# A change to a kernel

A Trainium2 kernel in raw Bass. Each change is traced through the code before it is run; then its result is given, and at the end why.

## The inputs

The reference program's inputs, by name, type and shape:

~~~text
L0_attn_X: float32 [2, 1024, 128]
L0_attn_Wq: float32 [8, 8]
L0_attn_Wk: float32 [8, 8]
L0_attn_Wv: float32 [8, 8]
L0_attn_Wo: float32 [128, 128]
L0_attn_bo: float32 [128]
L0_ffn_w_gate: float32 [128, 8]
L0_ffn_b_gate: float32 [8]
L0_ffn_W1: float32 [8, 128, 512]
L0_ffn_b1: float32 [8, 512]
L0_ffn_W2: float32 [8, 512, 128]
L0_ffn_b2: float32 [8, 128]
L1_attn_W_attn: float32 [128, 384]
L1_attn_b_attn: float32 [384]
L1_attn_W_proj: float32 [128, 128]
L1_attn_b_proj: float32 [128]
L1_attn_bias_table: float32 [32, 16]
L1_ffn_W_gate: float32 [128, 8]
L1_ffn_b_gate: float32 [8]
L1_ffn_W1: float32 [8, 128, 128]
L1_ffn_b1: float32 [8, 128]
L1_ffn_W2: float32 [8, 128, 128]
L1_ffn_b2: float32 [8, 128]
L2_attn_Wq: float32 [128, 128]
L2_attn_bq: float32 [128]
L2_attn_Wk: float32 [128, 128]
L2_attn_bk: float32 [128]
L2_attn_Wv: float32 [128, 128]
L2_attn_bv: float32 [128]
L2_attn_Wo: float32 [128, 128]
L2_attn_bo: float32 [128]
L2_ffn_w_gate: float32 [352, 128]
L2_ffn_w_up: float32 [352, 128]
L2_ffn_w_down: float32 [128, 352]
L3_attn_ln_w: float32 [128]
L3_attn_ln_b: float32 [128]
L3_attn_Wh: float32 [128, 512]
L3_attn_bh: float32 [512]
L3_attn_Wqk: float32 [128, 128]
L3_attn_bqk: float32 [128]
L3_attn_qk_w: float32 [4, 128]
L3_attn_qk_b: float32 [4, 128]
L3_attn_rel_table: float32 [32]
L3_attn_Wout: float32 [256, 128]
L3_attn_bout: float32 [128]
L3_ffn_attn_mask: bool [512, 512]
L3_ffn_Wg: float32 [128, 16]
L3_ffn_Wq: float32 [16, 128, 64]
L3_ffn_bq: float32 [16, 64]
L3_ffn_Wkv: float32 [16, 128, 128]
L3_ffn_bkv: float32 [16, 128]
L3_ffn_Wo: float32 [16, 64, 128]
L3_ffn_bo: float32 [128]
L3_ffn_ln_g: float32 [128]
L3_ffn_ln_b: float32 [128]
~~~

## The kernel

This version passes the check below. Parts that the changes do not touch are left out, as marked.

~~~python
from contextlib import ExitStack
import itertools
import numpy as np
import concourse.bass as bass
from concourse import mybir
F32 = mybir.dt.float32
BF16 = mybir.dt.bfloat16
I32 = mybir.dt.int32
ALU = mybir.AluOpType
ACT = mybir.ActivationFunctionType
AX = mybir.AxisListType
P = 128
BATCH = 2
SEQ = 1024
TOK = BATCH * SEQ
NT = TOK // P
BT = SEQ // P
# ... lines 18 to 20 left out
CHUNKS = 4
CT = NT // CHUNKS
# ... lines 23 to 29 left out
QUAD0, OTHERS, ALL_ROWS = slice(0, QUAD * HD), slice(QUAD * HD, P), slice(0, P)
# ... lines 31 to 39 left out
NB = (TOK + EXPERTS * (P - 1)) // P
# ... lines 41 to 63 left out
class Order:
    def __init__(self, nc, ctx, eng, name):
        self.eng, self.sem, self.n, self.base = eng, nc.alloc_semaphore(name), 0, None
    def done(self, ins):
        self.n += 1
        ins.then_inc(self.sem, 1)
    def settle(self):
        if self.base is None:
            self.eng.wait_ge(self.sem, self.n)
        else:
            self.eng.wait_ge(self.sem, self.base + self.n)
# ... lines 75 to 86 left out
def front_phase(nc, S, name, layer, xn, loads=None):
    with nc.cleanup_on_exit(), ExitStack() as ctx:
        sb = lambda n, s, d=F32: ctx.enter_context(nc.sbuf_tensor(f"{name}_{n}", s, d))
        sem = lambda n: nc.alloc_semaphore(f"{name}_{n}")
# ... lines 91 to 95 left out
        std = sb("std", [P, NT])
        rstd = sb("rstd", [P, NT])
        eps = sb("eps", [P, 1])
        rest = sb("rest", [P, 3, W])
        parts = S.parts
        v = S.vo[:, 1:, :].rearrange("p q s -> p (q s)").rearrange("p (b h t c) -> p b h t c", b=BATCH, h=HEADS, t=BT)
        tp = ctx.enter_context(nc.psum_tensor(f"{name}_tp", [P, 2, 512], F32))
        ps = ctx.enter_context(nc.psum_tensor(f"{name}_ps", [P, 3, 512], F32))
        pv = ctx.enter_context(nc.psum_tensor(f"{name}_pv", [P, 2, 512], F32))
        gp = ctx.enter_context(nc.psum_tensor(f"{name}_gp", [P, 512], F32))
# ... lines 106 to 115 stand in the diff
            pick = router(S)["pick"]
            mx = sb("mx", [P, 5, NT])
            total = sb("total", [P, P])
            picks = pick.rearrange("p t e -> p (t e)")
        block = ctx.enter_context(nc.Block())
        @block.tensor
        def _(pe):
            if first:
                pe.wait_ge(weights_loaded, 32)
                pe.wait_ge(scaled, 1)
                pe.wait_ge(gate_loaded, 48)
            for c in range(CHUNKS + 1):
                if c < CHUNKS:
# ... lines 129 to 133 left out
                    last.then_inc(turned, 1)
# ... lines 135 to 155 left out
                last.then_inc(gated, 1)
            if first:
                pe.wait_ge(picked, 1)
                nc.tensor.matmul(tp[:, 0, 0:P], picks, S.ranks[:, P:2 * P], start=True, stop=True
                                 ).then_inc(totalled, 1)
                nc.tensor.matmul(tp[:, 1, 0:P], S.ranks[:, 0:P], picks, start=True, stop=False)
                pe.wait_ge(total_kept, 1)
                nc.tensor.matmul(tp[:, 1, 0:P], total[:], S.ranks[:, 2 * P:3 * P], start=False, stop=True)
                nc.tensor.matmul(gp[:, 0:E], total[:], S.ranks[:, 3 * P:3 * P + E], start=True, stop=True
                                 ).then_inc(ranked, 1)
        @block.scalar
        def _(act):
# ... lines 168 to 185 left out
            for c in range(CHUNKS + 1):
                if c < CHUNKS:
                    act.wait_ge(turned, c + 1)
# ... lines 189 to 208 left out
            if first:
                act.wait_ge(shifted, 1)
                nc.scalar.activation(expo[:], logit[:], ACT.Exp).then_inc(exped, 1)
                act.wait_ge(totalled, 1)
                nc.scalar.copy(total[:], tp[:, 0, 0:P]).then_inc(total_kept, 1)
        @block.vector
        def _(dve):
            own = Order(nc, ctx, dve, f"{name}_dve")
            nc.vector.memset(eps[:], LN_EPS).then_inc(eps_set, 1)
            if first:
                for i in range(2):
                    own.done(nc.vector.memset(S.wfp[352 - 2 * P:P, (3 * i + 2) * P:(3 * i + 3) * P], 0.0))
                for q in range(6, NQUAD + 1):
                    nc.vector.memset(S.vo[:, q, :], 0.0).then_inc(v_cleared, 1)
# ... lines 223 to 228 stand in the diff
                for t in range(CT * c, CT * (c + 1)):
                    last = nc.vector.bn_aggr(mv[:, t, :], stats[:, t, :])
                last.then_inc(var_ready, 1)
            def normalise(c):
                dve.wait_ge(std_ready, c + 1)
                own.step(nc.vector.reciprocal(rstd[:, CT * c:CT * (c + 1)], std[:, CT * c:CT * (c + 1)]))
                for t in range(CT * c, CT * (c + 1)):
                    nc.vector.tensor_scalar(xn[:, t, 0:P], S.x[:, t, :], mv[:, t, 0:1], rstd[:, t:t + 1],
                                            ALU.subtract, ALU.mult).then_inc(xn_ready, 1)
            def divide(j):
# ... lines 239 to 252 left out
            def values(k):
                if k == 0:
                    dve.wait_ge(v_filled, 1)
# ... lines 256 to 264 left out
            def route():
# ... lines 266 to 271 left out
                dve.wait_ge(gated, CHUNKS)
# ... lines 273 to 275 left out
                nc.vector.tensor_tensor(logit[:], logit[:], spread(mx[:, 0, :]), ALU.subtract).then_inc(shifted, 1)
                dve.wait_ge(exped, 1)
# ... lines 278 to 282 left out
                nc.vector.tensor_tensor(pick, tie[:], spread(mx[:, 2, :]), ALU.is_equal).then_inc(picked, 1)
                own.step(nc.vector.tensor_reduce(mx[:, 3, :], expo[:], AX.X, ALU.add))
                own.step(nc.vector.reciprocal(mx[:, 4, :], mx[:, 3, :]))
                nc.vector.tensor_tensor(xn[:, :, P], mx[:, 1, :], mx[:, 4, :], ALU.mult).then_inc(routed, 1)
                nc.vector.tensor_copy(xn[:, :, P + 1], numbers).then_inc(routed, 1)
                dve.wait_ge(ranked, 1)
                nc.vector.tensor_scalar(router(S)["count"], gp[:, 0:E], 1.0 / P, (P / 2 - 0.5) / P, ALU.mult, ALU.add
                                        ).then_inc(routed, 1)
                nc.vector.tensor_copy(router(S)["rank"], tp[:, 1, 0:P].rearrange("p (t e) -> p t e", e=E)).then_inc(routed, 1)
                dve.wait_ge(routed, 4)
# ... lines 293 to 306 left out
            else:
                dve.wait_ge(gated, CHUNKS)
                nc.vector.tensor_tensor(S.logit[:], gp[:, 0:NT * E].rearrange("p (t e) -> p t e", e=E),
                                        S.gate_b[:, 1, :].unsqueeze(1).to_broadcast([P, NT, E]), ALU.add).then_inc(routed, 1)
                dve.wait_ge(routed, 1)
            dve.wait_ge(v_done, CHUNKS)
        @block.gpsimd
        def _(pool):
            if first:
                nc.gpsimd.memset(S.vo[:, 1:6, :], 0.0).then_inc(v_cleared, 1)
                pool.wait_ge(weights_loaded, 32)
                nc.gpsimd.tensor_scalar(S.wqk[0][0], S.wqk[0][0], 1.0 / np.sqrt(P), None, ALU.mult).then_inc(scaled, 1)
                nc.gpsimd.memset(ones_row[:], 1.0).then_inc(ones_set, 1)
                pool.wait_ge(v_cleared, 4)
            nc.gpsimd.memset(v[:, :, :, :, HD:HD + 1], 1.0).then_inc(v_filled, 1)
            if first:
                pool.wait_ge(S.first_stored, 2 * 96)
                for jj in range(2):
                    for dma in load_first_pass(pool, S, False, 0, 0, jj):
                        dma.then_inc(S.first_loaded[0], 16)
        @block.sync
        def _(sp):
            if first:
                x = loads["L0_attn_X"].rearrange("b (t p) c -> p (b t) c", p=P)
                for c in range(CHUNKS):
                    sp.dma_start(S.x[:, CT * c:CT * (c + 1), :], x[:, CT * c:CT * (c + 1), :]).then_inc(x_loaded[c], 16)
                sp.wait_ge(ones_set, 1)
                for jj in range(2):
                    sp.dma_start(S.b_still[64 * jj + ROWS:64 * jj + SROWS].rearrange("r b p t -> r (b p) t"),
                                 ones_row[:].unsqueeze(1).to_broadcast([2, 4, SEQ])).then_inc(ones_loaded, 16)
# ... lines 337 to 348 left out
def router(S):
# ... lines 350 to 355 left out
    assert at <= TOK
# ... lines 357 to 359 left out
def store_split(eng, S, k, side, rows):
    W = CT * P
    to = S.stack[k // 2, rows, :, side, k % 2 * W:(k % 2 + 1) * W]
    dmas = []
    for at, n in ((0, 3), (3, 2), (5, 1)):
        part = 0 if side else (0, 3, 5).index(at)
        src = S.parts[rows, k, side, part:part + (n if side else 1), :]
        dmas.append(eng.dma_start(to[:, at:at + n, :], src.to_broadcast([rows.stop - rows.start, n, W])))
    return dmas
def load_first_pass(eng, S, causal, q, pr, jj):
    src = S.stack_heads.rearrange("(q pr jj) r (s t) -> pr jj s q r t", pr=2, jj=2, s=2)
    to = slice(64 * jj, 64 * jj + ROWS)
    buf = q % 2
    dmas = [eng.dma_start(dst[to, buf, pr, :], src[pr, jj, s, q]) for s, dst in enumerate((S.a_still, S.a_moving))]
    if causal:
        dmas.append(eng.dma_start(S.bias_a[64 * jj:64 * (jj + 1), buf, pr, :], S.hankel(q * QUAD + (2 * pr + jj), PARTS)))
    return dmas
def unit_columns(unit, causal):
    return (512 * unit[2], min(512 * (unit[2] + 1), (unit[1] + 1) * P)) if causal else (0, SEQ)
def project_tile(nc, S, layer, t, out):
    return nc.tensor.matmul(out, S.vo[:, t // BT * (HEADS // QUAD), t % BT * P:(t % BT + 1) * P], S.heads_out[:, layer, :],
                            start=True, stop=True)
def gather_sums(eng, S, q):
    i = q % (HEADS // QUAD)
    return eng.dma_start(S.sums[VW * i:VW * (i + 1), :], S.vo[HD:P:VW, q, :].rearrange("j (k c) -> j k c", c=P))
def gather_rows(eng, S, q):
    i = q % (HEADS // QUAD)
    return [eng.dma_start(S.vo[VW * j + HD * i:VW * j + HD * (i + 1), q - i, :], S.vo[VW * j:VW * j + HD, q, :])
            for j in range(QUAD)]
def store_inverses(eng, S, inverse):
    return eng.dma_start(S.inverse_dram.rearrange("(p c) -> p c", c=P), inverse[:])
def load_inverses(eng, S, inverses):
    return [eng.dma_start(inverses[VW * j:VW * (j + 1), :],
                          bass.AP(S.inverse_dram.tensor, SEQ * j, [[QUAD * SEQ, HEADS // QUAD], [0, HD], [1, SEQ]]))
            for j in range(QUAD)]
def divide_heads(nc, S, batch, inverses):
    to = S.vo[:, batch * (HEADS // QUAD), :]
    return nc.gpsimd.tensor_tensor(to, to, inverses[:], ALU.mult)
def attention_phase(nc, S, name, causal, loads=(), weights=None, sort=False):
# ... lines 399 to 402 left out
    NM, WIDE = (3, 512) if causal else (2, SEQ)
# ... lines 404 to 428 left out
    with nc.cleanup_on_exit(), ExitStack() as ctx:
        sb = lambda n, s, d=F32: ctx.enter_context(nc.sbuf_tensor(f"{name}_{n}", s, d))
        sem = lambda n: nc.alloc_semaphore(f"{name}_{n}")
# ... lines 432 to 447 left out
        inverses = sb("inverses", [P, SEQ])
        sums_loaded, rows_moved, inverted, inverse_stored, inverses_loaded, divided, biased = (
            sem(n) for n in ("sums_loaded", "rows_moved", "inverted", "inverse_stored", "inverses_loaded", "divided", "biased"))
# ... lines 451 to 456 left out
        a_loaded = [sem(f"a_loaded{pr}") for pr in range(2)]
        b_loaded = [sem(f"b_loaded{buf}") for buf in range(2)]
        rows_loaded = [sem(f"rows_loaded{pr}") for pr in range(2)]
        ident_ready, late_loaded, m_full, m_empty, combined, upper_ready, lower_ready, e_full, p_full, p_empty, acc_empty = (
            sem(n) for n in ("ident_ready", "late_loaded", "m_full", "m_empty", "combined", "upper_ready", "lower_ready",
                             "e_full", "p_full", "p_empty", "acc_empty"))
        if sort:
            E = EXPERTS
            R = router(S)
            ends_ready = sem("ends_ready")
# ... lines 467 to 475 left out
            mask16 = spare[HALF:HALF + BT, 0:SEQ].bitcast(BF16).rearrange("b (i s) -> b i s", i=2)
            masks_loaded, masks_ready, masks_stored = (sem(n) for n in ("masks_loaded", "masks_ready", "masks_stored"))
            table_loaded, rel_filled, rows_full, bias_parts, bias_stored, scaled = (
                sem(n) for n in ("table_loaded", "rel_filled", "rows_full", "bias_parts", "bias_stored", "scaled"))
            rows_cleared, expert_loaded, rows_sorted, sorted_loaded = (
                sem(n) for n in ("rows_cleared", "expert_loaded", "rows_sorted", "sorted_loaded"))
        block = ctx.enter_context(nc.Block())
        def store_others(eng):
            for k in range(CHUNKS // BATCH):
                for side in range(2):
                    for dma in store_split(eng, S, k, side, OTHERS):
                        dma.then_inc(S.stored[k], 16)
        def load_maxima(eng, q, h, jj):
            row = 64 * jj + ROWS
            return eng.dma_start(S.b_moving[row:row + 2, q % 2, h], mparts[2 * BT * jj:2 * BT * (jj + 1), h, :])
        b_src = S.stack_heads.rearrange("(q pr jj) r (s t) -> jj s q r pr t", pr=2, jj=2, s=2)
        @block.sync
        def _(sp):
# ... lines 494 to 497 left out
            def load_b(q, buf):
# ... lines 499 to 504 left out
                sp.dma_start(slot_v[:, buf].rearrange("p j t c -> p (j t c)"),
                             S.vo[:, bass.ds(q + 1, 1), :].rearrange("p o c -> p (o c)")).then_inc(b_loaded[buf], 16)
# ... lines 507 to 513 left out
            def load_masks():
                keys = lambda n: mask16[:, 0:1, :].to_broadcast([BT, n, SEQ])
                queries = lambda h: mask16[:, 1:2, 512 * h:512 * (h + 1)].to_broadcast([BT, 2, 512])
                sp.wait_ge(masks_ready, 1)
                for jj in range(2):
                    a, b = (slice(64 * jj + n, 64 * jj + n + BT) for n in (ROWS, SROWS))
                    sp.dma_start(S.a_moving[a].rearrange("r f p t -> r (f p) t"), keys(4)).then_inc(masks_stored, 16)
                    sp.dma_start(S.a_still[a].rearrange("r f p t -> r (f p) t"),
                                 mask16[:, 1:2, :].to_broadcast([BT, 4, SEQ])).then_inc(masks_stored, 16)
# ... lines 523 to 574 left out
        def _(pool):
            def load_late(part):
                for dst, src in loads[part]:
# ... lines 578 to 622 left out
            def gather(q):
                pool.wait_ge(acc_empty, 2 * q + 3)
                if q == BQ:
                    pool.wait_ge(inverted, 1)
                gather_sums(pool, S, q).then_inc(sums_loaded, 16)
                if q % BQ:
                    pool.wait_ge(sums_loaded, 16 * (q + 1))
                    for dma in gather_rows(pool, S, q):
                        dma.then_inc(rows_moved, 16)
            def divide():
                pool.wait_ge(inverted, 1)
                store_inverses(pool, S, inverse).then_inc(inverse_stored, 16)
                pool.wait_ge(inverse_stored, 16)
# ... lines 636 to 638 left out
                pool.wait_ge(rows_moved, 16 * QUAD * (BQ - 1))
                divide_heads(nc, S, 0, inverses).then_inc(divided, 1)
                pool.wait_ge(divided, 1)
            if not sort:
                store_others(pool)
                add_bias()
                for q in range(NQUAD - 1):
                    gather(q)
                    if q == 0:
                        load_late(slice(0, None))
                    if q == BQ:
                        divide()
            else:
# ... lines 652 to 656 left out
                load_late(slice(0, third))
                reach(2, 10)
                load_late(slice(third, 2 * third))
                gather(0)
                reach(3, 4)
                load_late(slice(2 * third, None))
# ... lines 663 to 693 left out
            pool.wait_ge(sums_loaded, 16 * (NQUAD - 1))
            pool.wait_ge(rows_moved, 16 * QUAD * (NQUAD - 3))
        @block.tensor
        def _(pe):
# ... lines 698 to 703 left out
            def a_use(q, use):
# ... lines 705 to 713 left out
                rows, mine = slice(64 * jj, 64 * jj + AROWS), slice(64 * jj, 64 * (jj + 1))
# ... lines 715 to 732 left out
            def scores(q, g, j, buf):
# ... lines 734 to 740 left out
                rows, mine = slice(64 * jj, 64 * jj + BROWS), slice(64 * jj, 64 * (jj + 1))
# ... lines 742 to 749 left out
                for part in range(PARTS if near else 0):
                    for c in range(2):
                        at = kt * P + HALF * c - 512 * h
                        first, end = max(at, 0), min(at + NEARBY, 512)
                        if first < end:
                            last = nc.tensor.matmul(ebank[HALF * c:HALF * (c + 1), step % NE, first:end], turn,
                                                    bias_b[mine, buf, pr, part, first - at:end - at],
                                                    start=False, stop=part == PARTS - 1)
# ... lines 758 to 824 left out
        def _(act):
# ... lines 826 to 846 left out
            def copy_out(n):
# ... lines 848 to 850 left out
                nc.scalar.copy(S.vo[:, q, 512 * h:512 * (h + 1)], acc[:]).then_inc(acc_empty, 1)
# ... lines 852 to 865 left out
        def _(dve):
# ... lines 867 to 886 left out
            def invert():
                dve.wait_ge(sums_loaded, 16 * BQ)
                nc.vector.reciprocal(inverse[:], S.sums[:]).then_inc(inverted, 1)
# ... lines 890 to 967 left out
            def quantise_weights(i):
                part = weights[:, i * blocks * FP4:(i + 1) * blocks * FP4]
                own.step(fp4_steps(nc, own, part, part, blocks, fp4_tmp))
# ... lines 971 to 982 left out
def experts_and_projection(nc, S, name):
    BETWEEN = [9, 12, 15, 18]
    YB = 6
    with nc.cleanup_on_exit(), ExitStack() as ctx:
        sb = lambda n, s, d=F32: ctx.enter_context(nc.sbuf_tensor(f"{name}_{n}", s, d))
        sem = lambda n: nc.alloc_semaphore(f"{name}_{n}")
        xT = sb("xT", [P, 2, P])
        hid = sb("hid", [P, 2, MLP, P])
        raw = sb("raw", [P, 2, P])
        y = sb("y", [P, YB, P])
        own = sb("own", [P, 3, OUT_W])
# ... lines 994 to 1010 stand in the diff
        bias2 = lambda e: piece(e, BIAS2, P)
        def bring_back(eng, quarters):
            for i in range(YB):
# ... lines 1014 to 1022 stand in the diff
            def turn(b):
                if b >= 1:
                    pe.wait_ge(x_ready, b)
                nc.tensor.transpose(tp[:, 0, 0:P], S.sorted[:, b, 0:P], S.ident[:]).then_inc(turned, 1)
            def hidden(b):
                pe.wait_ge(x_ready, b + 1)
                pe.wait_ge(w_ready, b + 1)
                at[b] = expert_of(nc, S, b, mybir.EngineType.PE)
                if b >= 2:
                    pe.wait_ge(h_done, b - 1)
# ... lines 1033 to 1035 left out
                last.then_inc(h_full, 1)
            def output(b):
                if b >= 1:
                    pe.wait_ge(raw_ready, b)
                pe.wait_ge(h_done, b + 1)
# ... lines 1041 to 1043 left out
                last.then_inc(y_full, 1)
# ... lines 1045 to 1064 left out
        def _(act):
            def relu(b):
                act.wait_ge(h_full, b + 1)
                if b >= 2:
                    act.wait_ge(y_full, b - 1)
# ... lines 1070 to 1072 left out
                last.then_inc(h_done, 1)
# ... lines 1074 to 1077 left out
            act.wait_ge(h_done, NB)
            bring_back(act, (1, 3))
        @block.vector
        def _(dve):
            nc.vector.tensor_copy(token[:], S.sorted[:, :, P + 1]).then_inc(tokens_ready, 1)
            at = {}
            def take_weights(b):
                at[b] = expert_of(nc, S, b, mybir.EngineType.DVE)
                if b >= 3:
                    dve.wait_ge(h_done, b - 2)
                nc.vector.tensor_copy(own[:, b % 3, :], piece(at[b], 0, OUT_W)).then_inc(w_ready, 1)
            def take(b):
                dve.wait_ge(turned, b + 1)
                if b >= 2:
                    dve.wait_ge(h_full, b - 1)
                nc.vector.tensor_copy(xT[:, b % 2, :], tp[:, 0, 0:P]).then_inc(x_ready, 1)
# ... lines 1094 to 1097 left out
            def result(b):
                dve.wait_ge(y_full, b + 1)
                if b >= 2:
                    dve.wait_ge(y_ready, b - 1)
                nc.vector.tensor_tensor(raw[:, b % 2, :], yp[:, 0, 0:P], bias2(at[b]), ALU.add).then_inc(raw_ready, 1)
                dve.wait_ge(raw_ready, b + 1)
                if b >= YB:
                    dve.wait_ge(sent[b % YB], 16 * (b // YB))
                nc.vector.tensor_scalar(y[:, b % YB, :], raw[:, b % 2, :], S.sorted[:, b, P:P + 1], None,
                                        ALU.mult).then_inc(y_ready, 1)
# ... lines 1108 to 1111 left out
            for b in range(NB):
                if b + 2 < NB:
                    take_weights(b + 2)
                    take(b + 2)
                if b in BETWEEN:
                    project(BETWEEN.index(b))
                result(b)
                if b == 0:
                    dve.wait_ge(sums_loaded, 16)
                    nc.vector.reciprocal(inverse[:], S.sums[:]).then_inc(inverted, 1)
# ... lines 1122 to 1132 stand in the diff
            for b in range(NB):
                pool.wait_ge(y_ready, b + 1)
                nc.gpsimd.indirect_dma_start(
                    out=S.spread_dram, out_offset=bass.IndirectOffsetOnAxis(ap=token[:, b:b + 1], axis=0),
                    in_=y[:, b % YB, :], in_offset=None).then_inc(sent[b % YB], 16)
                if b == 5:
                    pool.wait_ge(inverses_loaded, 16 * QUAD)
                    pool.wait_ge(rows_moved, 16 * QUAD)
                    divide_heads(nc, S, 1, inverses).then_inc(divided, 1)
        @block.sync
        def _(sp):
            gather_sums(sp, S, NQUAD - 1).then_inc(sums_loaded, 16)
            for dma in gather_rows(sp, S, NQUAD - 1):
                dma.then_inc(rows_moved, 16)
            sp.wait_ge(inverted, 1)
            store_inverses(sp, S, inverse).then_inc(inverse_stored, 16)
            sp.wait_ge(inverse_stored, 16)
# ... lines 1150 to 1157 stand in the diff
    NC = TOK // CH
    HB = 3
    PROJECT = [10, 13]
    E = EXPERTS
    pairs = [(c, e) for c in range(NC) for e in range(E)]
    with nc.cleanup_on_exit(), ExitStack() as ctx:
        sb = lambda n, s, d=F32: ctx.enter_context(nc.sbuf_tensor(f"{name}_{n}", s, d))
        sem = lambda n: nc.alloc_semaphore(f"{name}_{n}")
        w = S.w
        wT = sb("wT", [P, P])
        wE = sb("wE", [E, TOK])
        hid = sb("hid", [P, 2, CH])
        inverse = sb("inverse", [P, P])
        inverses = sb("inverses", [P, SEQ])
# ... lines 1172 to 1176 left out
        sums_loaded, rows_moved, inverted, inverse_stored, inverses_loaded, divided, product, projected = (
            sem(n) for n in ("sums_loaded", "rows_moved", "inverted", "inverse_stored", "inverses_loaded", "divided", "product",
# ... lines 1179 to 1188 left out
        eps_set, var_ready, std_ready, shift_ready, xn_ready, inv_ready, scaled, magic_ready, rounding, next_ready = (
            sem(n) for n in ("eps_set", "var_ready", "std_ready", "shift_ready", "xn_ready", "inv_ready", "scaled", "magic_ready",
                             "rounding", "next_ready"))
        normal = lambda c: fp4_wide(S.xn[:].rearrange("p t c -> p (t c)")[:, c * CH:(c + 1) * CH])
        (w_turned, wT_ready, w_stored, wE_loaded, h_full, h_done, y_full, b_full, b_empty,
         added) = (sem(n) for n in (
             "w_turned", "wT_ready", "w_stored", "wE_loaded", "h_full", "h_done", "y_full",
# ... lines 1196 to 1198 left out
        def _(pe):
            def hidden(i):
                c, e = pairs[i]
                if i >= HB:
                    pe.wait_ge(h_done, i - HB + 1)
                nc.tensor.matmul(hp[:, i % HB, :], w1[:, e, :], S.xnT[:, c * CH:(c + 1) * CH],
                                 start=True, stop=True).then_inc(h_full, 1)
            def output(i):
                c, e = pairs[i]
                pe.wait_ge(h_done, i + 1)
# ... lines 1209 to 1213 left out
                last.then_inc(y_full, 1)
# ... lines 1215 to 1242 left out
        def _(act):
            for i, (c, e) in enumerate(pairs):
                if i >= 2:
                    act.wait_ge(y_full, i - 1)
                act.wait_ge(h_full, i + 1)
                nc.scalar.activation(hid[:, i % 2, :], hp[:, i % HB, :], ACT.Relu, bias=b1[:, e:e + 1]
                                     ).then_inc(h_done, 1)
                if c == 0:
                    continue
                part = slice(CT * (c - 1), CT * c)
                if e == 4:
                    act.wait_ge(eps_set, 1)
                    act.wait_ge(var_ready, c)
                    nc.scalar.activation(std[:, part], mv[:, part, 1], ACT.Sqrt, bias=eps[:]).then_inc(std_ready, 1)
# ... lines 1257 to 1263 left out
        def _(pool):
# ... lines 1265 to 1269 left out
            pool.wait_ge(rows_moved, 16 * QUAD)
            divide_heads(nc, S, 1, inverses).then_inc(divided, 1)
            pool.wait_ge(divided, 1)
            for c in range(2):
# ... lines 1274 to 1282 left out
                pool.wait_ge(h_full, E * (c + 1))
# ... lines 1284 to 1288 left out
        def _(sp):
            gather_sums(sp, S, NQUAD - 1).then_inc(sums_loaded, 16)
            for dma in gather_rows(sp, S, NQUAD - 1):
                dma.then_inc(rows_moved, 16)
            sp.wait_ge(inverted, 1)
            store_inverses(sp, S, inverse).then_inc(inverse_stored, 16)
            sp.wait_ge(inverse_stored, 16)
# ... lines 1296 to 1299 left out
        def _(dve):
            dve.wait_ge(w_turned, 1)
            nc.vector.tensor_copy(wT[:], gp[:, 0:P]).then_inc(wT_ready, 1)
            dve.wait_ge(sums_loaded, 16)
            nc.vector.reciprocal(inverse[:], S.sums[:]).then_inc(inverted, 1)
# ... lines 1305 to 1308 left out
            def measure(c, e):
# ... lines 1310 to 1319 left out
                if e == 5:
                    part = slice(CT * c, CT * (c + 1))
                    dve.wait_ge(std_ready, c + 1)
                    own.step(V.reciprocal(rstd[:, part], std[:, part]))
                    V.scalar_tensor_tensor(shift[:, part], mv[:, part, 0], -1.0, rstd[:, part], ALU.mult, ALU.mult
# ... lines 1325 to 1344 left out
            for i, (c, e) in enumerate(pairs):
                dve.wait_ge(y_full, i + 1)
# ... lines 1347 to 1356 left out
                if i in PROJECT:
                    k = PROJECT.index(i)
                    part = S.x[:, BT + CT * k:BT + CT * (k + 1), :]
                    dve.wait_ge(product, k + 1)
                    nc.vector.tensor_tensor(part, part, pr[:].rearrange("p (t c) -> p t c", c=P), ALU.add
                                            ).then_inc(projected, 1)
                if e == E - 1:
                    dve.wait_ge(b_full, c + 1)
                    part = S.x[:, CT * c:CT * (c + 1), :]
                    dve.wait_ge(added, done)
                    nc.vector.tensor_tensor(part, part, bp[:].rearrange("p (t c) -> p t c", c=P), ALU.add
# ... lines 1368 to 1380 left out
def fp4_steps(nc, own, src, out, blocks, tmp):
# ... lines 1382 to 1394 left out
    shifted = V.tensor_tensor(u, u, magic, ALU.add)
    if out is None:
        return shifted
    own.step(shifted)
    own.step(V.tensor_tensor(u, u, magic, ALU.subtract))
    return V.tensor_tensor(wide(out), wide(u), spread(big), ALU.mult)
def second_phase(nc, S, name):
# ... lines 1402 to 1407 left out
    with nc.cleanup_on_exit(), ExitStack() as ctx:
        sb = lambda n, s, d=F32: ctx.enter_context(nc.sbuf_tensor(f"{name}_{n}", s, d))
        sem = lambda n: nc.alloc_semaphore(f"{name}_{n}")
# ... lines 1411 to 1418 left out
        qT = sb("qT", [P, TOK])
# ... lines 1420 to 1433 left out
        xnT = sb("xnT", [P, TOK])
        xqT = sb("xqT", [P, TOK])
# ... lines 1436 to 1447 left out
        back = (yv, kp)
        (eps_set, ones_set, var_ready, std_ready, xn_ready, tp_full, tp_empty, q_full, q_expo, q_relu, q_ready, k_full,
         z_ready, k_expo, k_relu, k_ready, v_full, v_ready, kv_full, kv_taken, state_ready, biased, xu_ready, xq_ready,
         o_full, den_ready, r_ready, y_ready, y_turned, y_copied, product, moved, lifted, x_left,
         gu, siluted, h_ready, rounded, hq_ready, h_turned, h_copied, down, added) = (
            sem(n) for n in (
# ... lines 1454 to 1456 left out
                "r_ready", "y_ready", "y_turned", "y_copied", "product", "moved", "lifted", "x_left", "gate_up", "silu", "h_ready",
                "rounded", "hq_ready", "h_turned", "h_copied", "down", "added"))
        next_eps, next_var, next_std = sem("next_eps"), sem("next_var"), sem("next_std")
        order = [("x", c) for c in range(CHUNKS)] + [("w", 0), ("w", 1), ("w", 2)] + [("xq", c) for c in range(CHUNKS)]
        place = {what: i for i, what in enumerate(order)}
        chunk = lambda c: slice(c * W, (c + 1) * W)
        tile = lambda t: slice(t * P, (t + 1) * P)
        block = ctx.enter_context(nc.Block())
        @block.tensor
        def _(pe):
# ... lines 1467 to 1523 left out
            def attend(g):
                pe.wait_ge(state_ready, g * G // BT + 1)
                pe.wait_ge(q_ready, g * G // CT + 1)
                if g >= 2:
                    pe.wait_ge(y_ready, g - 1)
# ... lines 1529 to 1533 left out
            def turn_y(g):
                pe.wait_ge(y_ready, g + 1)
# ... lines 1536 to 1555 left out
            def turn_h(t):
# ... lines 1557 to 1559 left out
                for j, (at, w) in enumerate(FC):
                    o = (t % G) * F + at
                    last = nc.tensor.transpose(back[t % 2][0:w, 0, tile(j)], hq[:, t // G % 2, o:o + w], S.ident[:])
# ... lines 1563 to 1601 left out
            pe.wait_ge(y_ready, NG)
# ... lines 1603 to 1612 left out
        def _(act):
# ... lines 1614 to 1651 left out
            def take_h(t):
# ... lines 1653 to 1655 left out
                b = back[t % 2]
# ... lines 1657 to 1688 left out
            deviations(nc, S, slice(0, CT * (CHUNKS - 1))).then_inc(next_std, 1)
            act.wait_ge(next_std, 1)
        @block.gpsimd
        def _(pool):
            spread = lambda a: a.unsqueeze(2).to_broadcast([P, a.shape[1], FP4])
            for c in range(CHUNKS):
                s = slice(CT * c, CT * (c + 1))
# ... lines 1696 to 1712 left out
        def _(dve):
# ... lines 1714 to 1726 left out
            def normalise():
                part = slice(newest[0], NT)
                dve.wait_ge(std_ready, 1)
                own.step(V.reciprocal(rstd[:, part], std[:, part]))
# ... lines 1731 to 1773 left out
            def average(g):
# ... lines 1775 to 1782 left out
                V.tensor_tensor(y[:, g % 2].rearrange("p t (h d) -> p t h d", d=HD),
                                o[:, :, 0:P].rearrange("p t (h d) -> p t h d", d=HD),
                                rden[:, g % 2].unsqueeze(3).to_broadcast([P, G, HEADS, HD]), ALU.mult
                                ).then_inc(y_ready, 1)
# ... lines 1787 to 1859 left out
def deviations(nc, S, part):
    nc.scalar.activation(S.std3[:, 0, part], S.mv3[:, part, 1], ACT.Sqrt, bias=S.eps3[:, 0:1])
    return nc.scalar.activation(S.std3[:, 1, part], S.mv3[:, part, 1], ACT.Sqrt, bias=S.eps3[:, 1:2], scale=1.0 + LN_EPS)
def third_phase(nc, S, name, out):
    with nc.cleanup_on_exit(), ExitStack() as ctx:
        sb = lambda n, s, d=F32: ctx.enter_context(nc.sbuf_tensor(f"{name}_{n}", s, d))
        sem = lambda n: nc.alloc_semaphore(f"{name}_{n}")
# ... lines 1867 to 1876 left out
        gate = sb("gate", [P, 2, TOK])
        qk = sb("qk", [P, 2, W])
        quad_q, lin_q, quad_k, lin_k = (sb(n, [P, TOK]) for n in ("quad_q", "lin_q", "quad_k", "lin_k"))
# ... lines 1880 to 1885 left out
        gated = sb("gated", [P, 2, 2, P])
# ... lines 1887 to 1893 left out
        (var_ready, std_ready, z_ready, tp_full, z_copied, k_copied, pq_full, pq_empty, lin_ready,
         quad_ready, pv_full, pre_ready, hv_ready, moved, side, row_full, row_ready, row_stored, rev_loaded, rev_full,
         bias_ready, a_full, a_ready, st_full, st_ready, o_full, gated_ready, p_full, added, written) = (
            sem(n) for n in ("var_ready", "std_ready", "z_ready", "tp_full", "z_copied", "k_copied", "pq_full",
# ... lines 1898 to 1901 left out
        joined = sem("joined")
        turns = [("z", 0), ("z", 1), ("z", 2), ("k", 0), ("z", 3), ("k", 1), ("k", 2), ("k", 3)]
        place = {what: i for i, what in enumerate(turns)}
        chunk = lambda c: slice(c * W, (c + 1) * W)
        tile = lambda t: slice(t * P, (t + 1) * P)
# ... lines 1907 to 1920 left out
        def _(pe):
# ... lines 1922 to 1983 left out
            def project_out(t):
# ... lines 1985 to 1987 left out
                for j in range(2):
                    last = nc.tensor.matmul(pp[:, t % 2, 0:P], gated[:, t % 2, j, :], S.wo3[:, j, :],
# ... lines 1990 to 2019 left out
        def _(act):
# ... lines 2021 to 2048 left out
            for c in range(CHUNKS + 1):
                if c < CHUNKS:
                    take_z(c)
                if c == 0:
                    act.wait_ge(var_ready, 1)
                    deviations(nc, S, slice(NT - CT, NT)).then_inc(std_ready, 1)
# ... lines 2055 to 2069 left out
        def _(pool):
# ... lines 2071 to 2074 left out
            for c in range(CHUNKS):
                s = slice(CT * c, CT * (c + 1))
# ... lines 2077 to 2085 left out
        def _(dve):
# ... lines 2087 to 2095 left out
            def invert(part):
                own.step(nc.vector.reciprocal(rstd[:, :, part], std[:, :, part]))
# ... lines 2098 to 2108 left out
            invert(slice(0, NT - CT))
# ... lines 2110 to 2116 left out
            invert(slice(NT - CT, NT))
# ... lines 2118 to 2160 left out
            for t in range(NT + 1):
                if t + 1 < NT:
                    weights(t + 1)
                if t < NT:
# ... lines 2165 to 2167 left out
                    nc.vector.tensor_tensor(gated[:, t % 2], po[:, t % 2, 0:HIDDEN].rearrange("p (j c) -> p j c", c=P),
# ... lines 2169 to 2171 left out
def buckets():
# ... lines 2173 to 2179 left out
    turned = np.zeros_like(table)
    turned[:, :-1] = table[:, -2::-1]
    return np.concatenate([table, turned], axis=1)
def tile_masks():
    i = np.arange(SEQ)
# ... lines 2185 to 2203 left out
def rank_tables():
# ... lines 2205 to 2215 left out
    empty[:, P + 1] = TOK + np.arange(NB * P)
# ... lines 2217 to 2271 left out
def hand_over(nc, S, layer):
    S.first_stored = nc.alloc_semaphore(f"first_stored_{layer}")
    S.stored = [nc.alloc_semaphore(f"stored{k}_{layer}") for k in range(CHUNKS)]
    S.first_loaded = [nc.alloc_semaphore(f"first_loaded{pr}_{layer}") for pr in range(2)]
def network(nc, I, out, layers=(0, 1, 2, 3)):
    with ExitStack() as ctx:
        sb = lambda n, s, d=F32: ctx.enter_context(nc.sbuf_tensor(n, s, d))
        S = Store()
        S.x = sb("x", [P, NT, P])
        S.xn = sb("xn", [P, NT, P])
        S.xnT = sb("xnT", [P, TOK])
        S.ident = sb("ident", [P, P])
        S.anti32 = sb("anti32", [P, P])
        S.anti = sb("anti", [P, P], BF16)
        S.b_row = sb("b_row", [P, 6, P])
        S.b2col = sb("b2col", [P, 1])
        S.same_head = sb("same_head", [P, P])
        S.head_of = sb("head_of", [P, HEADS])
        S.wfp = sb("wfp", [P, 6 * P + 352])
        S.bqk_raw = sb("bqk_raw", [P, 2])
        S.bqk = sb("bqk", [P, 2])
        S.wt0 = sb("wt0", [P, 3, P])
        S.wot = sb("wot", [P, 4, P])
        S.gate_w = sb("gate_w", [P, 2, EXPERTS])
        S.gate_b = sb("gate_b", [P, 2, EXPERTS])
        S.falling = sb("falling", [P, EXPERTS])
        S.b1 = sb("b1", [P, EXPERTS])
        S.ranks = sb("ranks", [P, 3 * P + 2 * EXPERTS + NT + NB])
        S.slot = sb("slot", [P, NT], I32)
        S.expert_at = sb("expert_at", [P, NB], I32)
        S.b2_1 = sb("b2_1", [EXPERTS, P])
        S.w_dram = nc.dram_tensor("w_rows", (EXPERTS, TOK), F32).ap()
        S.quad_mask = sb("quad_mask", [P, 2, P])
        S.lin_mask = sb("lin_mask", [P, P])
        S.table3 = sb("table3", [BUCKETS, 2 * P])
        S.rel3 = sb("rel3", [BUCKETS, 1])
        S.wh3 = sb("wh3", [P, 4 * P])
        S.wqk3 = sb("wqk3", [P, P])
        S.wo3 = sb("wo3", [P, 2, P])
        S.bh3 = sb("bh3", [P, HIDDEN])
        S.col3 = sb("col3", [P, 3])
        S.ln3 = sb("ln3", [P, 2])
        S.row3 = sb("row3", [P, 3, P])
        S.aff3_raw = sb("aff3_raw", [P, 8])
        S.aff3 = sb("aff3", [P, 8])
        S.row3_dram = nc.dram_tensor("row3_dram", (1, 2 * P), F32).ap()
        S.bv = S.b_row[:, 2, :]
        stack = nc.dram_tensor("stack", (BATCH, P, NP_, 2, SEQ), BF16)
        S.trow = nc.dram_tensor("trow", (BATCH * HEADS, PARTS + 1, P + NEAR), BF16)
        S.stack = stack.ap()
        S.stack_heads = S.stack.rearrange("b (h d) n s t -> (b h) (d n) (s t)", h=HEADS)
        def hankel(n, part):
            at = S.trow.ap()[bass.ds(n, 1)].offset
            W = P + NEAR
            if part is None:
                return bass.AP(S.trow, at + P - HALF, [[1, HALF], [W, PARTS], [1, NEARBY]])
            return bass.AP(S.trow, at + part * W + NEAR - NEARBY, [[1, HALF], [1, NEARBY]])
        S.hankel = hankel
        first_half = ctx.enter_context(ExitStack())
        early = lambda n, s, d=F32: first_half.enter_context(nc.sbuf_tensor(n, s, d))
        S.vo = early("vo", [P, NQUAD + 1, SEQ])
        S.a_still = early("a_still", [P, 2, 2, SEQ], BF16)
        S.a_moving = early("a_moving", [P, 2, 2, SEQ], BF16)
        S.b_still = early("b_still", [P, 2, 2, SEQ], BF16)
        S.b_moving = early("b_moving", [P, 2, 2, 2, 512], BF16)
        S.wa1 = early("wa1", [P, 3 * P])
        S.inverse_dram = nc.dram_tensor("inverses", (HEADS * SEQ,), F32).ap()
        S.sums = early("sums", [P, P])
        S.heads_out = early("heads_out", [P, 2, P])
        S.sorted_dram = nc.dram_tensor("sorted_rows", (NB * P, ROW), F32).ap()
        S.spread_dram = nc.dram_tensor("spread_rows", (TOK + NB * P, P), F32).ap()
        S.expert_rows = I["expert_rows"]
        S.empty_rows = I["empty_rows"][:, 0:ROW]
        layer0 = ctx.enter_context(ExitStack())
        mine = lambda n, s, d=F32: layer0.enter_context(nc.sbuf_tensor(n, s, d))
        S.xr = mine("xr", [P, NT, ROW])
        S.expert = mine("expert", [P, EXPERTS, ERW])
        S.sorted = mine("sorted", [P, NB, ROW])
        S.wqk = [[S.wt0[:, 0, :], S.wt0[:, 1, :]], [S.wa1[:, 0:P], S.wa1[:, P:2 * P]]]
        S.wv = [S.wt0[:, 2, :], S.wa1[:, 2 * P:3 * P]]
        S.buckets, S.bias_table, S.tile_masks = I["buckets"], I["L1_attn_bias_table"], I["tile_masks"]
        if 0 in layers:
            with nc.cleanup_on_exit(), ExitStack() as both:
                n = CHUNKS * 2 * PARTS * CT * P
                S.parts = S.expert[:].rearrange("p e c -> p (e c)")[:, 0:n // 2].bitcast(BF16).rearrange(
                    "p (k s n w) -> p k s n w", k=CHUNKS, s=2, n=PARTS)
# ... lines 2358 to 2363 stand in the diff
        S.w2_1 = early("w2_1", [P, EXPERTS, 1, P])
        S.logit = early("logit", [P, NT, EXPERTS])
        S.w = early("w", [P, NT, EXPERTS])
        if 1 in layers:
            with nc.cleanup_on_exit(), ExitStack() as both:
                S.parts = both.enter_context(nc.sbuf_tensor("parts", [P, CHUNKS, 2, PARTS, CT * P], BF16))
                S.bias_a = both.enter_context(nc.sbuf_tensor("bias_a", [P, 2, 2, NEARBY], BF16))
                hand_over(nc, S, 1)
                front_phase(nc, S, "s1", 1, S.xn)
                expert_weights = [(S.w1_1[:], I["L1_ffn_W1"].rearrange("e c m -> c e m")),
# ... lines 2374 to 2377 left out
        S.mv3 = sb("mv3", [P, NT, 2])
        S.std3 = sb("std3", [P, 2, NT])
        S.eps3 = sb("eps3", [P, 2])
# ... lines 2381 to 2385 left out
def kernel(**inputs):
# ... lines 2387 to 2402 left out
    turned = lambda n: np.asarray(given.pop(n)).T
    qkv0 = np.zeros((HEADS, HD, 3, HEADS, HD), np.float32)
    for i, n in enumerate("qkv"):
        w = turned(f"L0_attn_W{n}")
# ... lines 2407 to 2410 left out
    for i, w in enumerate((turned("L0_attn_Wo"), np.asarray(given.pop("L1_attn_W_proj")))):
        heads_out[:, :, :, i] = w.reshape(HEADS // QUAD, QUAD, HD, P).transpose(1, 0, 2, 3)
    given["heads_out"] = heads_out.reshape(P, 2, P)
    given["turned_weights"] = np.stack([turned(f"L2_attn_W{n}") for n in "qkvo"], axis=1)
    given["L1_ffn_b1"] = turned("L1_ffn_b1")
    given["L3_attn_qk"] = np.concatenate([turned("L3_attn_qk_w"), turned("L3_attn_qk_b")], axis=1)
# ... lines 2417 to 2421 left out
    out = nc.dram_tensor("out_x", (BATCH, SEQ, P), F32, kind="ExternalOutput").ap()
# ... lines 2423 to 2425 left out
~~~

## The check

Each version is built for the chip and then run in the instruction-level simulator with its race detector on. The run must end, and the outputs must be finite and agree with the reference within bounds. A version can fail by a data race, a semaphore race, a deadlock, NaN or inf, wrong values, a read of memory that it has not written, or a refusal by the build. The simulator fills memory that was never written with NaN and refuses most reads of bytes that still belong to an earlier tile.

## Change 1, to the kernel above

~~~diff
--- before.py
+++ after.py
@@ -106,10 +106,10 @@
         x_loaded = [sem(f"x_loaded{c}") for c in range(CHUNKS)]
         (weights_loaded, scaled, v_cleared, gate_loaded, ones_set, ones_loaded, eps_set, var_ready, std_ready, xn_ready, turned,
          copied, proj, evac, rest_ready, mid_ready, split, v_proj, v_done, v_filled, gated, shifted, exped, picked,
-         totalled, total_kept, ranked, routed) = (sem(n) for n in (
+         totalled, total_kept, ranked, routed, rows_added) = (sem(n) for n in (
             "weights_loaded", "scaled", "v_cleared", "gate_loaded", "ones_set", "ones_loaded", "eps_set", "var_ready", "std_ready",
             "xn_ready", "turned", "copied", "proj", "evac", "rest_ready", "mid_ready", "split", "v_proj", "v_done",
-            "v_filled", "gated", "shifted", "exped", "picked", "totalled", "total_kept", "ranked", "routed"))
+            "v_filled", "gated", "shifted", "exped", "picked", "totalled", "total_kept", "ranked", "routed", "rows_added"))
         if first:
             ones_row = sb("ones_row", [2, SEQ], BF16)
             logit, expo, tie = (sb(n, [P, NT, E]) for n in ("logit", "expo", "tie"))
@@ -223,6 +223,12 @@
             def measure(c):
                 if first:
                     dve.wait_ge(x_loaded[c], 16)
+                else:
+                    part = slice(CT * c, CT * (c + 1))
+                    dve.wait_ge(S.returned[c], 16)
+                    nc.vector.tensor_tensor(S.x[:, part, :], S.x[:, part, :], S.back[:, part, :], ALU.add
+                                            ).then_inc(rows_added, 1)
+                    dve.wait_ge(rows_added, c + 1)
                 for t in range(CT * c, CT * (c + 1)):
                     own.done(nc.vector.bn_stats(stats[:, t, :], S.x[:, t, :]))
                 own.settle()
@@ -994,17 +1000,15 @@
         token = sb("token", [P, NB], I32)
         inverse = sb("inverse", [P, P])
         inverses = sb("inverses", [P, SEQ])
-        back = S.vo[:, 0:TOK // SEQ, :].rearrange("p q s -> p (q s)").rearrange("p (t c) -> p t c", c=P)
         bank = lambda n, k: ctx.enter_context(nc.psum_tensor(f"{name}_{n}", [P, k, 512], F32))
         tp, hp, yp = bank("tp", 1), bank("hp", 2), bank("yp", 1)
         pr = bank("pr", 2)
-        (turned, x_ready, h_full, h_done, y_full, raw_ready, y_ready, tokens_ready, summed, w_ready,
+        (turned, x_ready, h_full, h_done, y_full, raw_ready, y_ready, tokens_ready, w_ready,
          sums_loaded, rows_moved, inverted, inverse_stored, inverses_loaded, divided, product, added) = (
             sem(n) for n in ("turned", "x_ready", "h_full", "h_done", "y_full", "raw_ready", "y_ready",
-                             "tokens_ready", "summed", "w_ready", "sums_loaded", "rows_moved", "inverted", "inverse_stored",
+                             "tokens_ready", "w_ready", "sums_loaded", "rows_moved", "inverted", "inverse_stored",
                              "inverses_loaded", "divided", "product", "added"))
         sent = [sem(f"sent{i}") for i in range(YB)]
-        returned = [sem(f"returned{i}") for i in range(4)]
         block = ctx.enter_context(nc.Block())
         piece = lambda e, at, n: S.expert[:, bass.ds(e, 1), at:at + n].rearrange("p o c -> p (o c)")
         out_w = lambda e, m: piece(e, OUT_W + m * P, P)
@@ -1014,9 +1018,9 @@
                 eng.wait_ge(sent[i], 16 * ((NB - 1 - i) // YB + 1))
             for i in quarters:
                 part = slice(i * NT // 4, (i + 1) * NT // 4)
-                eng.dma_start(back[:, part, :],
+                eng.dma_start(S.back[:, part, :],
                               S.spread_dram[0:TOK].rearrange("(t p) c -> p t c", p=P)[:, part, :]
-                              ).then_inc(returned[i], 16)
+                              ).then_inc(S.returned[i], 16)
         @block.tensor
         def _(pe):
             at = {}
@@ -1122,11 +1126,6 @@
             for i in range(CT, BT):
                 project(i)
             dve.wait_ge(added, BT)
-            for i in range(4):
-                dve.wait_ge(returned[i], 16)
-                part = slice(i * NT // 4, (i + 1) * NT // 4)
-                nc.vector.tensor_tensor(S.x[:, part, :], S.x[:, part, :], back[:, part, :], ALU.add).then_inc(summed, 1)
-            dve.wait_ge(summed, 4)
         @block.gpsimd
         def _(pool):
             pool.wait_ge(tokens_ready, 1)
@@ -1150,8 +1149,6 @@
             for dma in load_inverses(sp, S, inverses):
                 dma.then_inc(inverses_loaded, 16)
             bring_back(sp, (0, 2))
-            for i in range(4):
-                sp.wait_ge(returned[i], 16)
 def moe_phase(nc, S, name, w1, b1, w2, b2):
     CH = 512
     CT = CH // P
@@ -2358,6 +2355,8 @@
                 hand_over(nc, S, 0)
                 front_phase(nc, S, "s0", 0, S.xr, I)
                 attention_phase(nc, S, "a0", False, late_loads(S, I), sort=True)
+            S.returned = [nc.alloc_semaphore(f"returned{i}") for i in range(CHUNKS)]
+            S.back = S.vo[:, 0:TOK // SEQ, :].rearrange("p q s -> p (q s)").rearrange("p (t c) -> p t c", c=P)
             experts_and_projection(nc, S, "m0")
         layer0.close()
         S.w1_1 = early("w1_1", [P, EXPERTS, P])
~~~

### Trace

1. The diff, in order.
- Hunk 1 adds a front-phase semaphore `rows_added`.
- Hunk 2 gives `measure(c)` an `else` branch for layer 1. It waits on `S.returned[c]`, adds `S.back[:, part, :]` into `S.x[:, part, :]` on the vector engine, and waits on `rows_added`.
- Hunk 3 drops the local `back`, `summed` and `returned` from `experts_and_projection`.
- Hunk 4 makes `bring_back` write `S.back` and increment `S.returned[i]`.
- Hunk 5 drops the four waits and adds on the vector queue.
- Hunk 6 drops the sync engine's four waits.
- Hunk 7 allocates `S.returned` and makes the view `S.back` over `S.vo[:, 0:2, :]`, inside the layer-0 `with nc.cleanup_on_exit(), ExitStack() as both:`.

2. Indices. TOK = 2048, NT = 16, CHUNKS = 4, CT = 4. In `bring_back`, quarter i covers tiles 4i to 4i+3. In `measure(c)`, `part` is 4c to 4c+3. Quarter 0 is tiles 0..3, quarter 2 is 8..11, quarter 3 is 12..15, and semaphore i pairs with chunk i. `S.back` has TOK // SEQ = 2 rows of 1024 columns, so 16 tiles of 128. The shapes agree. The add has three SBUF operands of float32, all starting at partition 0, which the vector engine accepts.

3. `rows_added`. The add increments by 1 and the next line waits for c + 1. At c = 0 the wait is 1, at c = 2 it is 3, at c = 3 it is 4. `bn_stats` reads `S.x` only after that wait, so the same-engine read-after-write is covered. The tuple and the name list both gain one entry at the end, so they match. In layer 0 the semaphore is unused.

4. Does layer 1's front phase read `S.x` elsewhere before the add? In the printed lines `normalise` reads it after `std_ready`, which follows `measure`. The parts left out are not judged. The old `added` wait for projected tiles remains in the expert phase: `dve.wait_ge(added, BT)`. That closes the other writer of `S.x` shown there.

5. Waits that went with the removed blocks. Before, the vector queue and the sync queue both waited for 16 on each `returned[i]`. So all four loads had landed, and their increments had been observed, before the phase ended. Now the sync queue ends by issuing quarters 0 and 2, and the scalar queue by issuing 1 and 3. No printed line in `experts_and_projection` waits for them. The Trainium skill's DMA page puts a fixed cost of about 2 µs on a DMA, mostly the receipt before the semaphore update, and says only the full 16 means that all data has landed. Leaving the block therefore orders nothing about these four loads.

6. Where does `S.returned` live? The line `S.returned = [nc.alloc_semaphore(f"returned{i}") for i in range(CHUNKS)]` stands at the indentation of `experts_and_projection(nc, S, "m0")`, within the outer layer-0 cleanup scope. `layer0.close()` is one level out, so that scope ends right after the expert phase. Layer 1 opens its own scope, calls `hand_over(nc, S, 1)` and then `front_phase(nc, S, "s1", 1, S.xn)`. `hand_over` allocates fresh semaphores for each layer inside each scope, which fits a scope that gives back, and clears, what was allocated in it. The body of `cleanup_on_exit` is not printed.

7. The consequence for `S.returned`. If the scope exit clears its semaphores, the clear comes while up to four loads are still to post increments of 16, and before the only wait, `dve.wait_ge(S.returned[c], 16)` in layer 1. The last loads are issued after the last scatter has completed: `bring_back` waits for `sent[i]` at 16 * ((NB - 1 - i) // YB + 1). The vector tail has only a few projections left by then. So clear and increment are unordered. If increments land first, the clear wipes 16 and the layer-1 wait never passes. If they land later, the wait passes by luck, and on a number that may already belong to a new semaphore. Nothing printed orders either case.

8. Now `S.back` itself, apart from the semaphore. Layer 1's value view is `v = S.vo[:, 1:, :]...`. The pool queue's first layer-1 instruction is `nc.gpsimd.memset(v[:, :, :, :, HD:HD + 1], 1.0).then_inc(v_filled, 1)`; the lines above it are under `if first`. `v_cleared` reaches 4 from one pool memset plus vector memsets for q = 6..NQUAD, so NQUAD = 8. `S.vo` row 1 is then the first 1024 columns of `v`, and it is also tiles 8..15 of `S.back`.

9. Does anything order that memset after quarters 2 and 3? The pool waits for nothing in layer 1 before that memset. The loads into row 1 signal only `S.returned[2]` and `S.returned[3]`, which the vector engine alone awaits. The memset writes one column in 32 of row 1 while those loads may still write the row, and while the vector adds for c = 2 and 3 read it. This is a real data race, and on the schedule where the ones land between load and add it puts 1.0 into the sums. Before the change the adds were done before the phase ended, so row 1 was dead by then.

10. Later writers of row 1 by `values(k)` stand partly in left-out lines; they wait for `v_filled`, which says nothing about the adds, but they are on the vector engine, which itself waits on `rows_added`. Row 0 (tiles 0..7) lies outside `v`, so chunks 0 and 1 are free of the memset. The reads of `S.vo` by the projection in the expert phase are of row 4, which `bring_back` does not write; the diff does not alter that.

11. Weighing. Two faults were found. The first met in time is at the end of the layer-0 scope: semaphores with increments still in flight are cleared and given back before their only wait. The second is a few instructions on: the unordered pool memset over row 1 of `S.back`. If the cleanup did not clear those semaphores, the data race would be the failure; if the clear came after the loads, a hang would be possible. The forecast is a semaphore race, with the data race as the close rival.

Verdict before the run: it fails with a semaphore race (chance of passing: 4 in 100).

### Result

The version failed with a data race.

~~~text
RaceCondition: Single-core race (core 0)
WRITE(vo) without proper synchronization with prior op WRITE(vo) that updates returned2 to 16, but this WRITE only waited on returned2 >= 0 since its last clear or decrement (96 increments before that are not counted). The prior op is SDMA packets on HWDGE queue of SP (qSPDynamicHW) engines 0,1,2,3,4,5,6,7,8,9,10,11,12,13,14,15 (#204 on engine 0).
Prior Instruction I-7322 :  SP DMACopy out=[dt.float32@vo_set+1024:[[9216, 128], [128, 4], [1, 128]]] in=[dt.float32@spread_rows_set+131072:[[128, 128], [16384, 4], [1, 128]]] queue=qSPDynamicHW mode=Copy oob_is_err=True cce_op=AluOpType.bypass single_packet=False ant_dge_precooked=True  update:S[returned2]+=16
Current Instruction I-7618 :  PL Memset out=[dt.float32@vo_set+1032:[[9216, 128], [32, 256]]] mode=Const constant=1065353216  update:S[s1_v_filled]++1
~~~

## Trying a fix

Steps 8 and 9 found it: I-7618 is layer 1's `v_filled` memset, I-7322 quarter 2's load into `vo+1024`. A wait could deadlock `values`, whose order is unprinted. `S.xn` is rewritten only behind each add. Steps 6 and 7's scope slip is mended by allocating `S.returned` outside.

~~~diff
--- before.py
+++ after.py
@@ -2348,4 +2348,6 @@
         S.wv = [S.wt0[:, 2, :], S.wa1[:, 2 * P:3 * P]]
         S.buckets, S.bias_table, S.tile_masks = I["buckets"], I["L1_attn_bias_table"], I["tile_masks"]
+        S.returned = [nc.alloc_semaphore(f"returned{i}") for i in range(CHUNKS)]
+        S.back = S.xn
         if 0 in layers:
             with nc.cleanup_on_exit(), ExitStack() as both:
@@ -2356,6 +2358,4 @@
                 front_phase(nc, S, "s0", 0, S.xr, I)
                 attention_phase(nc, S, "a0", False, late_loads(S, I), sort=True)
-            S.returned = [nc.alloc_semaphore(f"returned{i}") for i in range(CHUNKS)]
-            S.back = S.vo[:, 0:TOK // SEQ, :].rearrange("p q s -> p (q s)").rearrange("p (t c) -> p t c", c=P)
             experts_and_projection(nc, S, "m0")
         layer0.close()
~~~

The loads no longer touch `S.vo`, and `normalise(c)` writes chunk c of `S.xn` only after the add for c, on the same engine and behind a wait. The semaphores outlive the layer-0 scope, at the price of four held to the end. The risk is a left-out use of `S.xn` in the expert phase, such as a view made by `router`; its lasting results seem to be in `S.slot` and `S.expert_at`. A pass is likely. Chance of passing: 80 in 100.

The patched version passed the check.

With the loads going to `S.xn` the check finds no race; the patched version was not run on a chip. The patch cures the fault, gives up no overlap, and ties up `S.xn` from the expert phase on. "Scope slip" is false: `S.returned` already stood outside the `with` block, and no run tested its move alone. The four semaphores would outlive the layer-0 scope and be held to the end without the move too, so that is neither a gain nor a price of the patch. The deadlock over `values` and the freedom of `S.xn` were guesses at left-out lines.

## Why change 1 failed

The rule that decides the case is in the Trainium skill's DMA page: the full completion increment is the ordering that a kernel author has, and for these loads, issued on the sync and scalar queues, it orders only an engine that awaits it, directly or through another wait. The removed waits on `returned[i]` kept the expert phase open until all four loads had landed, which protected the memset.

A chip would be at risk too: a late load would overwrite the ones, and ones written between load and add would enter `S.x` (not run).

The trace in hindsight. Step 1 already misplaces hunk 7 when it puts the allocation and the view "inside the layer-0" `with` block, and step 6 repeats the error: "within the outer layer-0 cleanup scope". In the diff those lines and `experts_and_projection(nc, S, "m0")` are indented like the `with nc.cleanup_on_exit(), ExitStack() as both:` line, while the body (`hand_over(nc, S, 0)`) is one level deeper. That scope has therefore closed before the semaphores are allocated, and the expert phase opens its own after that.

Step 7's clear with loads in flight has no such scope to come from, and the hang built on it falls too.

Steps 8 and 9 were right and name the reported pair. Step 11 ranked it second on the strength of the misread indentation.

To carry over. When a wait for DMA loads moves from the end of one phase into the next, list every access to the destination in the next phase. Check that each read of the loaded data is ordered after the loads, and each write after the loads and after their readers. Read a `with` block's extent from the indentation before claiming that its exit clears a semaphore.
